# A change to a kernel

A Trainium2 kernel in raw Bass for eight cores. Each change is traced through the code before it is run; then its result is given, and at the end why.

## The inputs

From the reference program:

~~~python
kernel_name = 'mk_seq_preln_d1_jaxref_2048_12f9f8'
def setup_inputs(seed: int = 0):
    np.random.seed(seed)
    _w = jnp.asarray
    def _L0_attn_setup():
        import jax, jax.numpy as jnp
        import numpy as np
        D_MODEL = 2048
        NUM_HEADS = 32
        NUM_KV_HEADS = 8
        HEAD_DIM = D_MODEL // NUM_HEADS
        KV_DIM = NUM_KV_HEADS * HEAD_DIM
        key = jax.random.key(seed)
        ks = jax.random.split(key, 9)
        s = 1.0 / np.sqrt(D_MODEL)
        x = jax.random.normal(ks[0], (4, 1024, D_MODEL), dtype=jnp.float32)
        Wq = jax.random.uniform(ks[1], (D_MODEL, D_MODEL), jnp.float32, -s, s)
        bq = jax.random.uniform(ks[2], (D_MODEL,), jnp.float32, -s, s)
        Wk = jax.random.uniform(ks[3], (D_MODEL, KV_DIM), jnp.float32, -s, s)
        bk = jax.random.uniform(ks[4], (KV_DIM,), jnp.float32, -s, s)
        Wv = jax.random.uniform(ks[5], (D_MODEL, KV_DIM), jnp.float32, -s, s)
        bv = jax.random.uniform(ks[6], (KV_DIM,), jnp.float32, -s, s)
        Wo = jax.random.uniform(ks[7], (D_MODEL, D_MODEL), jnp.float32, -s, s)
        bo = jax.random.uniform(ks[8], (D_MODEL,), jnp.float32, -s, s)
        return {'x': x, 'Wq': Wq, 'bq': bq, 'Wk': Wk, 'bk': bk, 'Wv': Wv, 'bv': bv, 'Wo': Wo, 'bo': bo}
    _L0_attn_in = _L0_attn_setup()
    def _L0_ffn_setup():
        import jax, jax.numpy as jnp
        import numpy as np
        ZERO_POINT = 128.0
        def _dequant(wq, scale):
            return (wq.astype(jnp.float32) - ZERO_POINT) * scale[:, None]
        key = jax.random.key(seed)
        ks = jax.random.split(key, 7)
        H, I = (2048, 8192)
        B, S = (2, 2048)
        hidden_state = jax.random.normal(ks[0], (B, S, H), dtype=jnp.float32)
        gate_w = jax.random.randint(ks[1], (I, H), 0, 256, dtype=jnp.int32)
        up_w = jax.random.randint(ks[2], (I, H), 0, 256, dtype=jnp.int32)
        down_w = jax.random.randint(ks[3], (H, I), 0, 256, dtype=jnp.int32)
        gate_scale = jax.random.uniform(ks[4], (I,), dtype=jnp.float32) * 0.02
        up_scale = jax.random.uniform(ks[5], (I,), dtype=jnp.float32) * 0.02
        down_scale = jax.random.uniform(ks[6], (H,), dtype=jnp.float32) * 0.02
        return {'hidden_state': hidden_state, 'gate_w': gate_w, 'gate_scale': gate_scale, 'up_w': up_w, 'up_scale': up_scale, 'down_w': down_w, 'down_scale': down_scale}
    _L0_ffn_in = _L0_ffn_setup()
    _d = {
        "L0_attn_x": _L0_attn_in["x"],
        "L0_attn_Wq": _L0_attn_in["Wq"],
        "L0_attn_bq": _L0_attn_in["bq"],
        "L0_attn_Wk": _L0_attn_in["Wk"],
        "L0_attn_bk": _L0_attn_in["bk"],
        "L0_attn_Wv": _L0_attn_in["Wv"],
        "L0_attn_bv": _L0_attn_in["bv"],
        "L0_attn_Wo": _L0_attn_in["Wo"],
        "L0_attn_bo": _L0_attn_in["bo"],
        "L0_ffn_gate_w": _L0_ffn_in["gate_w"],
        "L0_ffn_gate_scale": _L0_ffn_in["gate_scale"],
        "L0_ffn_up_w": _L0_ffn_in["up_w"],
        "L0_ffn_up_scale": _L0_ffn_in["up_scale"],
        "L0_ffn_down_w": _L0_ffn_in["down_w"],
        "L0_ffn_down_scale": _L0_ffn_in["down_scale"],
    }
    _x0 = _d["L0_attn_x"]
    _d["L0_attn_x"] = jax.random.normal(jax.random.fold_in(jax.random.key(seed), 1), (4, 2048, 2048), dtype=_x0.dtype)
    del _x0
    return _d
~~~

## The kernel

This version passes the check below. Parts that the changes do not touch are left out, as marked.

~~~python
import numpy as np
import ml_dtypes
import concourse.bass as bass
import concourse.mybir as mybir
from concourse.bass_utils import run_bass_kernel_spmd
from contextlib import ExitStack
F32 = mybir.dt.float32
BF16 = mybir.dt.bfloat16
I32 = mybir.dt.int32
U8 = mybir.dt.uint8
AF = mybir.ActivationFunctionType
ALU = mybir.AluOpType
AX = mybir.AxisListType
P = 128
D = 2048
S = 2048
TOK = 1024
KVD = 512
NH, NKV, HD = 32, 8, 64
II = 8192
EPS = 1e-5
KB = 1024
ARENA_BYTES = 203 * KB
def _heads_of_pair(pj):
    j2, i = divmod(pj, 4)
    return 8 * j2 + i, 8 * j2 + 4 + i
def build_program():
    nc = bass.Bass("TRN2", target_bir_lowering=False)
    xt = nc.dram_tensor("xt", [S, D], F32, kind="ExternalInput")
    wq = nc.dram_tensor("wq", [16, P, D], F32, kind="ExternalInput")
    wk = nc.dram_tensor("wk", [4, P, D], F32, kind="ExternalInput")
    wv = nc.dram_tensor("wv", [2, P, 4096], F32, kind="ExternalInput")
    wo = nc.dram_tensor("wo", [4, P, II], F32, kind="ExternalInput")
    bq2 = nc.dram_tensor("bq2", [P, 16], F32, kind="ExternalInput")
    bk2 = nc.dram_tensor("bk2", [P, 4], F32, kind="ExternalInput")
    bvb = nc.dram_tensor("bvb", [P, KVD], F32, kind="ExternalInput")
    bob = nc.dram_tensor("bob", [P, D], F32, kind="ExternalInput")
    gwt = nc.dram_tensor("gwt", [32, P, 4096], I32, kind="ExternalInput")
    uwt = nc.dram_tensor("uwt", [32, P, 4096], I32, kind="ExternalInput")
    dwt = nc.dram_tensor("dwt", [32, 512, 1024], I32, kind="ExternalInput")
    gs2 = nc.dram_tensor("gs2", [P, 64], F32, kind="ExternalInput")
    us2 = nc.dram_tensor("us2", [P, 64], F32, kind="ExternalInput")
    dsb_d = nc.dram_tensor("dsb", [P, D], F32, kind="ExternalInput")
    ident_d = nc.dram_tensor("ident", [P, P], BF16, kind="ExternalInput")
    out_d = nc.dram_tensor("out", [TOK, D], F32, kind="ExternalOutput")
    x2d = nc.dram_tensor("x2d", [TOK, D], F32, kind="Internal")
    hmd = nc.dram_tensor("hmd", [12, P, D], BF16, kind="Internal")
    dws = nc.dram_tensor("dws", [32, 512, 1024], BF16, kind="Internal")
    with ExitStack() as ctx:
        def sbuf(name, shape, dtype):
            return ctx.enter_context(nc.sbuf_tensor(name, shape, dtype))
        def psum(name, shape, dtype):
            return ctx.enter_context(nc.psum_tensor(name, shape, dtype))
# ... lines 54 to 56 left out
        def bfv(off, cols):
            return vb[:, off // 2: off // 2 + cols]
        def f32v(off, cols):
            return vf[:, off // 4: off // 4 + cols]
        identb = sbuf("identb", [P, P], BF16)
        bq2b = sbuf("bq2b", [P, 16], F32)
        bk2b = sbuf("bk2b", [P, 4], F32)
# ... lines 64 to 69 left out
        PS_A = psum("PS_A", [P, 1024], F32)
        PS_B = psum("PS_B", [P, 1024], F32)
        PS_C = psum("PS_C", [P, 1024], F32)
        PS_D = psum("PS_D", [P, 1024], F32)
        PS_TR = PS_D.bitcast(BF16)
        def sem(name):
            return ctx.enter_context(nc.semaphore(name))
        def sems(name, n):
            return [sem("%s%d" % (name, i)) for i in range(n)]
        q_ident, q_const, q_bob, q_wv = sem("ident"), sem("const"), sem("bob"), sems("wv", 2)
        q_x, q_wk, q_wq, q_wo = sems("x", 4), sems("wk", 4), sems("wq", 4), sems("wo", 4)
        q_xc, q_x2c = sems("xc", 4), sems("x2c", 4)
        q_xr, q_x2o = sems("xr", 5), sems("x2o", 5)
        q_raw, q_hsp, q_hrl = sems("raw", 4), sem("hsp"), sems("hrl", 3)
        q_dwc, q_ring, q_ds, q_xl = sems("dwc", 2), sems("ring", 13), sems("ds", 2), sems("xl", 2)
        q_prev, q_pret, q_prec = sems("prev", 4), sems("pret", 4), sems("prec", 4)
        q_ox, q_ot, q_ov, q_last = sems("ox", 4), sems("ot", 4), sems("ov", 4), sem("last")
        p_tr, p_v, p_k, p_q = sem("p_tr"), sem("p_v"), sem("p_k"), sem("p_q")
        p_score, p_ctx, p_w, p_wo = sem("p_score"), sem("p_ctx"), sem("p_w"), sem("p_wo")
        p_prod, p_dn = sem("p_prod"), sem("p_dn")
        a_warm, a_ln, a_rstd, a_tr, a_k = (sem("a_warm"), sem("a_ln"), sem("a_rstd"),
                                           sem("a_tr"), sem("a_k"))
        a_exp, a_cen, a_s5, a_gate = sem("a_exp"), sem("a_cen"), sem("a_s5"), sem("a_gate")
        a_dcen, a_dt = sem("a_dcen"), sem("a_dt")
        v_eps, v_st, v_mv, v_norm, v_val, v_q = (sem("v_eps"), sem("v_st"), sem("v_mv"),
                                                 sem("v_norm"), sem("v_val"), sem("v_q"))
        v_ctu, v_sum, v_rec, v_nm = sem("v_ctu"), sem("v_sum"), sem("v_rec"), sem("v_nm")
        v_w, v_wst, v_x2, v_x2st = sem("v_w"), sem("v_wst"), sem("v_x2"), sem("v_x2st")
        v_tr7, v_xs = sem("v_tr7"), sem("v_xs")
        v_ws, v_bw, v_bv, v_bv2 = sem("v_ws"), sem("v_bw"), sem("v_bv"), sem("v_bv2")
        v_t11, v_t22, v_hm = sem("v_t11"), sem("v_t22"), sem("v_hm")
        v_wf, v_xf = sem("v_wf"), sem("v_xf")
        v_d0v, v_d1x, v_d1t, v_d2v, v_d2t = (sem("v_d0v"), sem("v_d1x"), sem("v_d1t"),
                                             sem("v_d2v"), sem("v_d2t"))
        v_d2e, v_d3x, v_d3t, v_d3y = sem("v_d2e"), sem("v_d3x"), sem("v_d3t"), sem("v_d3y")
        v_scl, v_fin, v_finv, v_fint = sem("v_scl"), sem("v_fin"), sem("v_finv"), sem("v_fint")
        g_ones, g_join, g_bo = sem("g_ones"), sem("g_join"), sem("g_bo")
        HT_KB = {0: 82, 1: 0, 2: 66, 3: 130}
        def HT(b, c):
            return bfv((HT_KB[b] + c) * KB, 512)
        def HT_all(b):
            return bfv(HT_KB[b] * KB, 16 * 512).rearrange("p (c n) -> p c n", c=16)
        def KT(j2):
            return bfv((16 + 4 * j2) * KB, 2048)
        def V128(t):
            return bfv((32 + 2 * t) * KB, 1024)
        def CTXT(qh, dc):
            return bfv((66 + 16 * qh + dc) * KB, 512)
        def WK(m):
            return bfv((98 + 4 * m) * KB, D)
        WV = bfv(114 * KB, II).rearrange("p (h c n) -> p h c n", h=2, c=16)
        def WQ(i):
            return bfv((130 + 4 * (i % 4)) * KB, D)
        XT_KB = [146, 154, 170, 178]
        def XT(g):
            return f32v(XT_KB[g % 4] * KB, D)
        def HB(g):
            return bfv((186 + 4 * (g % 3)) * KB, D)
        def PT(n):
            return bfv((146 + 2 * (n % 8)) * KB, 1024)
        def QT(grp, i):
            return bfv(((162, 166, 198)[grp % 3] + i) * KB, 512)
        def CTU(h):
            return f32v((170 + 2 * (h % 4)) * KB, 512)
        def REC(h):
            return f32v((178 + 2 * (h % 2)) * KB, 512)
        BOB = f32v(182 * KB, D)
        def XC(w):
            return f32v((190 + 2 * (w % 4)) * KB, 512)
        def half(ps, i):
            return ps[:, (i % 2) * 512:(i % 2) * 512 + 512]
        CT_BANK = half(PS_D, 0)
        FILL_BANK = half(PS_D, 1)
        def blk(kb, cols=512):
            return bfv(kb * KB, cols)
        WO_KB = {0: 98, 1: 114, 2: 98, 3: 114}
        WO2 = [bfv(kb * KB, II) for kb in (0, 130, 98, 114)]
        XR_KB = {0: 16, 4: 24, 1: 56, 2: 40, 5: 170, 3: 16, 6: 24, 7: 16}
        XRS = {0: 0, 4: 1, 1: 2, 2: 3, 5: 4, 3: 0, 6: 1, 7: 0}
        XR_N = {0: 16, 4: 16, 1: 16, 2: 16, 5: 16, 3: 32, 6: 32, 7: 48}
        X2O_N = {4: 16, 5: 16, 6: 32, 7: 16}
        def XR(tm):
            return f32v(XR_KB[tm] * KB, D)
        def HB2(i):
            return bfv((198, 146)[i % 2] * KB, D)
        XS_KB = {4: 32, 3: 40, 6: 48, 7: 56, 1: 150}
        def XS(j):
            return bfv(XS_KB[j] * KB, 4096)
        def xsv(j):
            return XS(j).rearrange("p (c n) -> p c n", c=8)
        RAW_KB = [190, 98, 106, 114]
        def RAW(i):
            return bfv((182 if i == 1 else RAW_KB[i % 4]) * KB, 4096)
        SUM_KB = [158, 122]
        SUM_IDX = {5: 0, 1: 1, 2: 2, 7: 3, 6: 4}
        def SUM(i, j):
            return bfv((SUM_KB[i % 2] + 2 * SUM_IDX[j]) * KB, 1024)
        def WT(s):
            return f32v((132 + 4 * s) * KB, 512)
        def VT(s):
            return f32v((134 + 4 * s) * KB, 512)
        GS_IDX = {11: 0, 12: 1, 21: 2, 22: 3}
        def GSL(j):
            return bfv((140 + GS_IDX[j]) * KB, 512)
        PSALL = [PS_A, PS_B, PS_C, PS_D]
        PS3 = [PS_C, PS_B, PS_A]
        def BK(i):
            return PSALL[i // 2][:, (i % 2) * 512:(i % 2) * 512 + 512]
        H2_KB = {(0, 0): 66, (1, 0): 74, (0, 1): 82, (1, 1): 90}
        def B_(hh, th):
            return bfv(H2_KB[(hh, th)] * KB, 4096).rearrange("p (c n) -> p c n", c=8)
# ... lines 181 to 192 left out
        RG_KB = [190, 192, 194, 196, 98, 100, 102, 104, 114, 120, 130, 94, 96]
        GRP_BANKS = {"E": [6, 7, 0, 1], "D": [2, 3, 4, 5]}
        STEPS = list(range(6, 16)) + list(range(6))
        WS = {11: 0, 12: 1, 21: 2, 22: 3}
        def RG(r):
            return bfv(RG_KB[r] * KB, 1024)
        def WF(f):
            return bfv((106 + 2 * f) * KB, 1024)
        def XF(f):
            return bfv((166, 168, 116, 118)[f] * KB, 1024)
        def T_(i):
            return f32v((122 + 2 * i) * KB, 512)
        def V_(i):
            return f32v((132 + 2 * i) * KB, 512)
        def DS(n):
            return f32v((140 + 2 * n) * KB, 512)
        def X2P(i):
            return f32v((66 + 2 * i) * KB, 512)
        def XL(i):
            return f32v((90 + 2 * i) * KB, 512)
        def XT4(i):
            return XL(i) if i < 2 else f32v((166, 168)[i - 2] * KB, 512)
        def gb(g, i):
            return BK(GRP_BANKS[g][i])
        def xhm(p, m, k):
            return blk(hm_used[p][(k - 1) * 2 + m - 1])
        ORDER = [8, 9, 10, 11, 12, 13, 14, 15, 0, 1, 2, 3, 4, 5, 6, 7]
        def trdst(g, h):
            b, bt = divmod(ORDER[g], 4)
            return HT_all(b)[:, h * 8:(h + 1) * 8, bt * P:(bt + 1) * P]
        def tr_half(h):
            return PS_TR[:, h * 1024:(h + 1) * 1024].rearrange("p (c n) -> p c n", c=8)
        units = [(qh, pj, qq) for qh in range(2) for pj in range(16) for qq in range(2)]
        FILL = [("Q", k) for k in range(1, 24)]
        k_, w_ = 24, 0
        for c_ in "QQWQQWWQWQWQWQWWWWWWWWWW":
            if c_ == "Q":
                FILL.append(("Q", k_))
                k_ += 1
            else:
                FILL.append(("W", w_))
                w_ += 1
        share = {}
        for i_ in range(23):
            share[i_] = list(range(1 + i_ * 127 // 23, 1 + (i_ + 1) * 127 // 23))
        for i_ in range(24):
            share[23 + i_] = list(range(128 + i_ * 128 // 24, 128 + (i_ + 1) * 128 // 24))
        def ctx_steps(k):
            n = [2 * k - 3, 2 * k - 2]
            if n[1] % 8 == 0:
                n = n[:1]
            if n[0] % 8 == 1:
                n = [n[0] - 1] + n
            return [m for m in n if 0 <= m < 512]
        def sum_steps(k):
            return [m for n in ctx_steps(k) if n % 4 == 3 for m in range(n - 3, n + 1)]
        FILL_AT = {}
        for i_, ks in share.items():
            left = 16
            w8 = [{1: 3.4, 3: 3.4}.get(len(ctx_steps(k)), 2.4 if sum_steps(k) else 4.4)
                  for k in ks]
            for j_, k in enumerate(ks):
                c_ = round(left * w8[j_] / sum(w8[j_:]))
                FILL_AT[k] = (i_, 16 - left, 16 - left + c_)
                left -= c_
        WO_AT = {}
        def place(pieces, at, step):
            for piece in pieces:
                while at in WO_AT:
                    at += 1
                WO_AT[at] = piece
                at += step
        w_end = {FILL[i_][1]: ks[-1] for i_, ks in share.items() if FILL[i_][0] == "W"}
        q_end = {FILL[i_][1]: ks[-1] for i_, ks in share.items() if FILL[i_][0] == "Q"}
        place([(0, 0, 98, c_) for c_ in range(16)], 16, 4)
        place([(1, 1, 114, c_) for c_ in range(16)], 80, 4)
        place([(2, 2, 98, c_) for c_ in range(16)], w_end[3], 2)
        place([(3, 3, 114, c_) for c_ in range(16)], w_end[7], 1)
        place([(4, 0, 0, c_) for c_ in range(16)], q_end[31], 1)
        place([(5, 1, 130, c_) for c_ in range(16)], q_end[31] + 1, 1)
        last_of_tile = {ks[-1] for ks in share.values()}
        DIV_AT, todo = {}, []
        for k in range(258):
            todo += [(m // 8, part) for m in sum_steps(k) if m % 8 == 7 for part in range(2)]
            if todo and k not in last_of_tile:
                DIV_AT[k] = todo.pop(0)
        DIV_END = todo
        def fill_begins(k, kind):
            if k in FILL_AT and FILL_AT[k][1] == 0 < FILL_AT[k][2]:
                if FILL[FILL_AT[k][0]][0] == kind:
                    return FILL[FILL_AT[k][0]][1]
            return None
        def fill_ends(k, kind):
            if k in FILL_AT and FILL_AT[k][1] < FILL_AT[k][2] == 16:
                if FILL[FILL_AT[k][0]][0] == kind:
                    return FILL[FILL_AT[k][0]][1]
            return None
        SEQ = [0, 1, 4, 2, 5, 3, 6, 7]
        def n_tr2(tm, h):
            return 32 + 2 * SEQ.index(tm) + h + 1
        PROD_ORDER = (5, 4, 1, 3, 2, 7, 6)
        PRODS = ([(0, 4), (1, 4)] + [(0, j) for j in PROD_ORDER if j != 4]
                 + [(1, j) for j in PROD_ORDER if j != 4]
                 + [(u, j) for u in range(2, 64) for j in PROD_ORDER])
        PROD_NO = {prod: i + 1 for i, prod in enumerate(PRODS)}
        def n_prod(u, j):
            return PROD_NO[(u, j)]
        def n_ws(i, j):
            return 5 * i + (5, 1, 2, 7, 6).index(j) + 1
        def n_hid(p, pos):
            return 4 * p + (12, 21, 11, 22).index(pos) + 1
        N_XS = {4: 12, 1: 17, 3: 18, 7: 19, 6: 20}
        PROD_X = {5: (11, 12, ALU.add), 1: (11, 22, ALU.add), 3: (11, 0, None),
                  7: (12, 22, ALU.subtract), 6: (21, 11, ALU.subtract),
                  2: (21, 22, ALU.add), 4: (22, 0, None)}
        SLOTS = [((("E", 5), ("D", 1)), (22, 11)),
# ... lines 309 to 311 left out
        G = [(nu, sl, st) for nu in range(2) for sl in range(4) for st in range(16)]
        NG = len(G)
        LOADS = [(g, qt) for g, (nu, sl, st) in enumerate(G) for qt in SLOTS[sl][1]]
        LOAD_NO = {load: i for i, load in enumerate(LOADS)}
        def ring_of(g, qt):
            return LOAD_NO[(g, qt)] % 13
        def n_ring(g, qt):
            return 16 * (LOAD_NO[(g, qt)] // 13 + 1)
# ... lines 320 to 338 left out
        def down_order(g):
            nu, sl, st = G[g]
            return SLOTS[sl][0][::-1] if (sl, st) == (2, 15) else SLOTS[sl][0]
        def in_tail(g):
            return G[g][0] == 1 and G[g][1] == 3 and G[g][2] >= 12
# ... lines 344 to 351 left out
        def last_step(nu, sl):
            return (nu * 4 + sl) * 16 + 15
        XSEQ = [(i, 0, 1) for i in range(4)]
# ... lines 355 to 358 left out
        FORMS_AT = {-1: [0]}
# ... lines 360 to 368 left out
        def out_tile(tm, nu, n):
            c = nu * 1024 + n * 512
            return out_d[tm * P:(tm + 1) * P, c:c + 512]
        def x2_part(tm, nu, n):
            c = nu * 1024 + n * 512
            return x2d[tm * P:(tm + 1) * P, c:c + 512]
        def tensor_program(e):
            def transposes(src, h):
                for c in range(8):
                    c8 = h * 8 + c
                    t = e.transpose(PS_TR[:, h * 1024 + c * P:h * 1024 + (c + 1) * P],
                                    src[:, c8 * P:(c8 + 1) * P], identb[:])
                t.then_inc(p_tr, 1)
            def transpose_tile(g):
                if g == 0:
                    e.wait_ge(q_ident, 16)
                e.wait_ge(v_norm, g + 1)
                for h in range(2):
                    if g:
                        e.wait_ge(a_tr, 2 * (g - 1) + h + 1)
                    transposes(HB(g), h)
            def values(g):
                b, bt = divmod(ORDER[g], 4)
                if g >= 2:
                    e.wait_ge(v_val, g - 1)
                e.wait_ge(a_tr, 2 * g + 2)
                if g == 0:
                    for h in range(2):
                        e.wait_ge(q_wv[h], 16)
                        for c in range(16):
                            m = e.matmul(PS_A[:, h * 256:(h + 1) * 256],
                                         HT(b, c)[:, bt * P:(bt + 1) * P], WV[:, h, c, :],
                                         start=(c == 0), stop=(c == 15))
                else:
                    for c in range(16):
                        m = e.matmul(half(PS_A, g).rearrange("p (h n) -> p h n", h=2),
                                     HT(b, c)[:, bt * P:(bt + 1) * P], WV[:, :, c, :],
                                     start=(c == 0), stop=(c == 15))
                m.then_inc(p_v, 1)
            def keys(i):
                b, m = ORDER[4 * (i // 4)] // 4, i % 4
                if i < 4:
                    e.wait_ge(q_wk[m], 16)
                e.wait_ge(a_tr, 2 * (4 * (i // 4) + 3) + 2)
                if i >= 2:
                    e.wait_ge(a_k, i - 1)
                for c in range(16):
                    t = e.matmul(half(PS_B, i), WK(m)[:, c * P:(c + 1) * P], HT(b, c),
                                 start=(c == 0), stop=(c == 15))
                t.then_inc(p_k, 1)
            def queries(k, ps, c0, c1, cols):
                if c0 == 0:
                    e.wait_ge(q_wq[k % 4], 64 * (k // 4 + 1))
                for c in range(c0, c1):
                    for r in range(0, P, cols):
                        m = e.matmul(ps[r:r + cols, :],
                                     WQ(k)[:, c * P + r:c * P + r + cols],
                                     HT(k // 16, c), start=(c == 0), stop=(c == 15))
                if c1 == 16:
                    m.then_inc(p_q, 1)
            transpose_tile(0)
            values(0)
            for g in range(16):
                if g + 1 < 16:
                    transpose_tile(g + 1)
                if g:
                    values(g)
                if g >= 4:
                    keys(g - 4)
            for i in range(12, 16):
                keys(i)
            queries(0, half(PS_C, 0), 0, 16, P)
            def scores(n):
                u, st = divmod(n, 8)
                qh, pj, qq = units[u]
                j2, i = divmod(pj, 4)
                grp = u // 8
                ps = (PS_A, PS_B, PS_C)[n % 3]
                if n == 0:
                    e.wait_ge(v_val, 16)
                    e.wait_ge(a_k, 16)
                if n >= 3:
                    e.wait_ge(a_exp, n - 2)
                if st == 0 and qq == 0:
                    e.wait_ge(v_q, 4 * grp + i + 1)
                for k2 in range(2):
                    kc = 2 * st + k2
                    for hh in range(2):
                        r = slice(64 * hh, 64 * hh + 64)
                        m = e.matmul(ps[:, hh * 512 + k2 * 256:hh * 512 + k2 * 256 + 256],
                                     KT(j2)[r, kc * P:(kc + 1) * P],
                                     QT(grp, i)[r, qq * 256:qq * 256 + 256],
                                     start=True, stop=True)
                m.then_inc(p_score, 1)
            def context(n):
                u, st = divmod(n, 8)
                j2 = units[u][1] // 4
                if n == 0:
                    e.wait_ge(g_ones, 1)
# ... lines 468 to 470 left out
                for k2 in range(2):
                    for d in range(2):
                        for hh in range(2):
                            c = hh * 512 + k2 * 256
                            r = 64 * d + 32 * hh
                            v = (2 * j2 + hh) * P + 32 * d
                            e.matmul(CT_BANK[r:r + 32, 0:256],
                                     V128(2 * st + k2)[:, v:v + 32],
                                     PT(n)[:, c:c + 256], start=(st == 0 and k2 == 0),
                                     stop=(st == 7 and k2 == 1), skip_group_check=True)
            def softmax_sums(n):
                u, st = divmod(n, 8)
                for k2 in range(2):
                    for hh in range(2):
                        c = hh * 512 + k2 * 256
                        r = 64 * k2 + 32 * hh
                        m = e.matmul(CT_BANK[r:r + 32, 256:512],
                                     V128(2 * st + k2)[:, 64:96], PT(n)[:, c:c + 256],
                                     start=False, stop=(st == 7), skip_group_check=True)
                m.then_inc(p_ctx, 1)
            def fill_bank_free(f):
                if f == 0:
                    e.wait_ge(a_tr, 32)
                elif FILL[f - 1][0] == "Q":
                    e.wait_ge(v_q, FILL[f - 1][1] + 1)
                else:
                    e.wait_ge(v_w, FILL[f - 1][1] + 1)
            def project(w, c0, c1):
                n, tm = divmod(w, 4)
                if c0 == 0:
                    e.wait_ge(q_wo[n], 256)
                    e.wait_ge(v_nm, 64)
                for dc in range(c0, c1):
                    for r in range(0, P, 32):
                        m = e.matmul(FILL_BANK[r:r + 32, :],
                                     CTXT(0, dc)[:, tm * P + r:tm * P + r + 32],
                                     bfv(WO_KB[n] * KB, II)[:, dc * 512:(dc + 1) * 512],
                                     start=(dc == 0), stop=(dc == 15))
                if c1 == 16:
                    m.then_inc(p_w, 1)
            for k in range(258):
# ... lines 512 to 518 left out
                if k in FILL_AT:
                    f, c0, c1 = FILL_AT[k]
                    kind, t = FILL[f]
                    if c0 == 0 < c1:
                        fill_bank_free(f)
                    if c1 > c0 and kind == "Q":
                        queries(t, FILL_BANK, c0, c1, 32)
                    elif c1 > c0:
                        project(t, c0, c1)
            def project_part(tm, h, dcs):
                for dc in dcs:
                    for n in range(2):
                        m = e.matmul(PS3[(2 * (tm - 4) + h) % 3][:, n * 512:n * 512 + 512],
                                     CTXT(1, dc)[:, (tm - 4) * P:(tm - 3) * P],
                                     WO2[2 * h + n][:, dc * 512:(dc + 1) * 512],
                                     start=(dc == 0), stop=(dc == 15))
                return m
            def project_tile(tm, h):
                if 2 * (tm - 4) + h > 2:
                    e.wait_ge(v_x2, 2 * (tm - 4) + h - 2)
                project_part(tm, h, range(16)).then_inc(p_wo, 1)
            def transpose_tile2(tm):
                i = SEQ.index(tm)
                e.wait_ge(v_norm, 16 + i + 1)
                for h in range(2):
                    if i:
                        e.wait_ge(a_tr, n_tr2(SEQ[i - 1], h))
                    else:
                        e.wait_ge(v_w, 16)
                        e.wait_ge(v_ctu, 64)
                    transposes(HB2(i), h)
# ... lines 550 to 585 left out
            def factor_w(u, j):
                if j == 3:
                    return RAW(u)[:, 0:1024]
                if j == 4:
                    return RAW(u)[:, 3072:4096]
                return SUM(u, j)
            def factor_x(j, c):
                if j == 2:
                    return blk(66 + c)
                if j == 5:
                    return blk(90 + c)
                return XS(j)[:, c * 512:(c + 1) * 512]
            def product(u, j, bank, first):
                if u == 0 and j in N_XS:
                    e.wait_ge(v_xs, N_XS[j])
                w = factor_w(u, j)
                for c in range(8):
                    m = e.matmul(BK(bank), w[:, c * P:(c + 1) * P], factor_x(j, c),
                                 start=(first and c == 0), stop=(c == 7),
                                 skip_group_check=not first)
                m.then_inc(p_prod, 1)
# ... lines 607 to 707 left out
        def scalar_program(e):
            def rstd(k):
                s = mv[k % 8]
                e.wait_ge(v_mv, k + 1)
                e.activation(s[:, 2:3], s[:, 1:2], AF.Ln, bias=epsb[:],
                             scale=1.0).then_inc(a_ln, 1)
                e.wait_ge(a_ln, k + 1)
                e.activation(s[:, 3:4], s[:, 2:3], AF.Exp, bias=0.0,
                             scale=-0.5).then_inc(a_rstd, 1)
            def evict_tile(g):
                for h in range(2):
                    e.wait_ge(p_tr, 2 * g + h + 1)
                    e.activation(trdst(g, h), tr_half(h), AF.Copy, bias=0.0,
                                 scale=1.0).then_inc(a_tr, 1)
            def evict_keys(i):
                b, m = ORDER[4 * (i // 4)] // 4, i % 4
                if i == 0:
                    e.wait_ge(q_const, 32)
                e.wait_ge(p_k, i + 1)
                e.activation(KT(m)[:, b * 512:(b + 1) * 512], half(PS_B, i), AF.Identity,
                             bias=bk2b[:, m:m + 1], scale=1.0).then_inc(a_k, 1)
            e.wait_ge(v_eps, 1)
            e.activation(mv[7][:, 2:3], epsb[:], AF.Ln, bias=0.0,
                         scale=1.0).then_inc(a_warm, 1)
            rstd(0)
            evict_tile(0)
            rstd(1)
            rstd(2)
            for g in range(16):
                if g + 1 < 16:
                    evict_tile(g + 1)
                if g + 3 < 16:
                    rstd(g + 3)
                if g >= 4:
                    evict_keys(g - 4)
            for i in range(12, 16):
                evict_keys(i)
            for n in range(512):
                if n == 0:
                    e.wait_ge(v_norm, 16)
                e.wait_ge(p_score, n + 1)
                e.activation(PT(n), (PS_A, PS_B, PS_C)[n % 3][:], AF.Exp, bias=0.0,
                             scale=0.125).then_inc(a_exp, 1)
            def evict_tile2(tm):
                for h in range(2):
                    e.wait_ge(p_tr, n_tr2(tm, h))
                    e.activation(B_(h, tm // 4)[:, :, (tm % 4) * P:(tm % 4 + 1) * P],
                                 tr_half(h), AF.Copy, bias=0.0, scale=1.0).then_inc(a_tr, 1)
            def center(i, q):
                if q == (3 if i == 1 else 0):
                    e.wait_ge(q_raw[i % 4], 16 * (i // 4 + 1))
                v = RAW(i)[:, q * 1024:(q + 1) * 1024]
                e.activation(v, v, AF.Copy, bias=-128.0, scale=1.0).then_inc(a_cen, 1)
# ... lines 761 to 781 left out
            def gate(p, pos, isub, src):
                if p > 0:
                    e.wait_ge(v_hm, n_hid(p - 1, pos))
                e.activation(GSL(pos), src, AF.Silu, bias=0.0,
                             scale=gs2b[:, 2 * p + isub:2 * p + isub + 1]).then_inc(a_gate, 1)
            for u in range(64):
                p, up = divmod(u, 2)
                bd, be = 3 * up + 1, 3 * up + 2
                W, V = WT(up), VT(up)
# ... lines 791 to 817 left out
            def form_free(g, grp):
                if wf_before[(g, grp)] is None:
                    e.wait_ge(p_prod, n_prod(62, 6))
                else:
                    e.wait_ge(p_dn, n_dn[wf_before[(g, grp)] + (3,)])
            def centred(g, qt, dst, c, grp=None):
                e.wait_ge(q_ring[ring_of(g, qt)], n_ring(g, qt))
                if grp is not None:
                    form_free(g, grp)
                e.activation(dst, RG(ring_of(g, qt)), AF.Copy, bias=c,
                             scale=1.0).then_inc(a_dcen, 1)
            def centre_forms(g):
                sl = G[g][1]
                if sl == 0:
                    centred(g, 22, WF(wf_at[(g, "E")]), -128.0, "E")
                    centred(g, 11, RG(ring_of(g, 11)), -128.0)
                elif sl == 1:
                    centred(g, 21, RG(ring_of(g, 21)), -256.0)
                elif sl == 2:
                    centred(g, 12, RG(ring_of(g, 12)), -128.0)
                    centred(g, 11, WF(wf_at[(g, "D")]), -128.0, "D")
# ... lines 839 to 850 left out
        def vector_program(e):
            def normalise(k, dst, src, s):
                e.wait_ge(a_rstd, k + 1)
                e.tensor_scalar(dst, src, s[:, 0:1], s[:, 3:4], ALU.subtract,
                                ALU.mult).then_inc(v_norm, 1)
            def statistics(g):
                e.wait_ge(q_x[g % 4], 16 * (g // 4 + 1))
                for c in range(4):
                    e.bn_stats(bns[g % 8][:, c * 6:(c + 1) * 6],
                               XT(g)[:, c * 512:(c + 1) * 512]).then_inc(v_st, 1)
                e.wait_ge(v_st, 4 * g + 4)
                e.bn_aggr(mv[g % 8][:, 0:2], bns[g % 8][:]).then_inc(v_mv, 1)
            def normalise_tile(g):
                if g >= 3:
                    e.wait_ge(p_tr, 2 * (g - 3) + 2)
                normalise(g, HB(g), XT(g), mv[g % 8])
            def evict_values(g):
                if g == 0:
                    e.wait_ge(q_const, 32)
                e.wait_ge(p_v, g + 1)
                e.tensor_add(
                    V128(ORDER[g]).rearrange("p (k n) -> p k n", k=8)[:, :, 0:64],
                    half(PS_A, g).rearrange("p (k n) -> p k n", k=8),
                    bvbb.rearrange("p (k n) -> p k n", k=8)).then_inc(v_val, 1)
            def evict_queries(k, ps):
                e.wait_ge(p_q, k + 1)
                if k == 0:
                    e.wait_ge(q_const, 80)
                e.tensor_scalar_add(QT(k // 4, k % 4), ps,
                                    bq2b[:, k % 16:k % 16 + 1]).then_inc(v_q, 1)
# ... lines 881 to 889 left out
                if g + 2 < 16:
                    normalise_tile(g + 2)
                if g + 3 < 16:
                    statistics(g + 3)
            evict_values(15)
            evict_queries(0, half(PS_C, 0))
            def copy_context(u):
                e.wait_ge(p_ctx, 8 * u + 8)
                if u >= 4:
                    e.wait_ge(v_nm, 2 * (u - 4) + 2)
                e.tensor_copy(CTU(u), CT_BANK).then_inc(v_ctu, 1)
            def divide(u, part):
                qh, pj, qq = units[u]
                if part == 0:
                    e.wait_ge(v_ctu, u + 1)
# ... lines 905 to 913 left out
                for r in (0, 64):
                    e.tensor_mul(CTXT(qh, pj)[r:r + 64, qq * 256:qq * 256 + 256],
                                 CTU(u)[r:r + 64, 0:256],
                                 REC(u)[0:64, 256:512]).then_inc(v_nm, 1)
            def join_projection(w):
                n, tm = divmod(w, 4)
                e.wait_ge(p_w, w + 1)
                e.wait_ge(g_bo, w + 1)
                e.tensor_tensor(XC(w), FILL_BANK, XC(w), ALU.add).then_inc(v_w, 1)
                e.wait_ge(v_w, w + 1)
                e.bn_stats(bns[tm][:, n * 6:(n + 1) * 6], XC(w)).then_inc(v_wst, 1)
            for k in range(258):
                for m in sum_steps(k):
                    if m % 8 == 7:
                        copy_context(m // 8)
                if fill_ends(k, "Q") is not None:
                    evict_queries(fill_ends(k, "Q"), FILL_BANK)
                if fill_ends(k, "W") is not None:
                    join_projection(fill_ends(k, "W"))
                if k in DIV_AT:
                    divide(*DIV_AT[k])
            for u, part in DIV_END:
                divide(u, part)
            def aggregate(tm):
                e.bn_aggr(mv[tm][:, 0:2], bns[tm][:]).then_inc(v_mv, 1)
            def normalise_tile2(tm):
                i = SEQ.index(tm)
                if tm < 4:
                    e.wait_ge(q_xr[XRS[tm]], XR_N[tm])
                if i >= 2:
                    e.wait_ge(p_tr, n_tr2(SEQ[i - 2], 1))
                normalise(16 + tm, HB2(i), XR(tm), mv[tm])
# ... lines 946 to 974 left out
            def x_sum4(tm):
                c = slice(tm * P, (tm + 1) * P)
                e.wait_ge(a_tr, n_tr2(tm, 1))
                e.tensor_tensor(xsv(4)[:, :, c], B_(1, 0)[:, :, c], B_(0, 0)[:, :, c],
                                ALU.subtract).then_inc(v_xs, 1)
            def weight_sum(i, j):
                qa, qb, op = {5: (0, 1, ALU.add), 1: (0, 3, ALU.add), 2: (2, 3, ALU.add),
                              7: (1, 3, ALU.subtract), 6: (2, 0, ALU.subtract)}[j]
                e.wait_ge(a_cen, 4 * i + 4)
                if i >= 2:
                    e.wait_ge(p_prod, n_prod(i - 2, j))
                r = RAW(i)
                e.tensor_tensor(SUM(i, j), r[:, qa * 1024:(qa + 1) * 1024],
                                r[:, qb * 1024:(qb + 1) * 1024], op).then_inc(v_ws, 1)
# ... lines 989 to 1032 left out
            def hidden(p, pos, isub, th, src):
                e.wait_ge(a_gate, n_hid(p, pos))
                if pos == 12 and p == 0:
                    for tm in (4, 5, 6, 7):
                        e.wait_ge(q_x2o[XRS[tm]], X2O_N[tm])
                if pos == 12 and p >= 12:
                    e.wait_ge(q_hsp, 192)
                e.scalar_tensor_tensor(blk(hm_made[p][isub * 2 + th]), src,
                                       us2b[:, 2 * p + isub:2 * p + isub + 1], GSL(pos),
                                       ALU.mult, ALU.mult).then_inc(v_hm, 1)
            def form_free(g, grp):
                if wf_before[(g, grp)] is None:
                    e.wait_ge(p_prod, n_prod(62, 6))
                else:
                    e.wait_ge(p_dn, n_dn[wf_before[(g, grp)] + (3,)])
            def weight_form(g, grp, qa, qb, op):
                e.tensor_tensor(WF(wf_at[(g, grp)]), RG(ring_of(g, qa)),
                                qb, op).then_inc(v_wf, 1)
# ... lines 1051 to 1092 left out
            for u in range(64):
                p, up = divmod(u, 2)
                ba, bd, be = 3 * up, 3 * up + 1, 3 * up + 2
                W, V = WT(up), VT(up)
# ... lines 1097 to 1139 left out
            def add_residual(k, view):
                e.wait_ge(q_xl[k % 2], 16 * (k // 2 + 1))
                e.tensor_tensor(view, view, XL(k % 2), ALU.add).then_inc(v_fin, 1)
# ... lines 1143 to 1241 left out
        def sync_program(e):
            def load_x(g):
                if g >= 4:
                    e.wait_ge(v_norm, g - 3)
                e.dma_start(XT(g), xt[ORDER[g] * P:(ORDER[g] + 1) * P, :]
                            ).then_inc(q_x[g % 4], 16)
# ... lines 1248 to 1253 left out
            e.dma_start(bvbb[:], bvb[:]).then_inc(q_const, 16)
            e.dma_start(bk2b[:], bk2[:]).then_inc(q_const, 16)
            for g in range(4, 16):
                load_x(g)
# ... lines 1258 to 1263 left out
            def join_bias(j):
                tm, n = 4 + j // 4, j % 4
                rows, cols = slice(tm * P, (tm + 1) * P), slice(n * 512, (n + 1) * 512)
                if j >= 4:
                    e.wait_ge(q_x2c[n], 16 * (j // 4))
                e.dma_start(XC(j), xt[rows, cols]).then_inc(q_xc[n], 16)
                e.wait_ge(g_join, j + 1)
                e.dma_start(x2d[rows, cols], XC(j)).then_inc(q_x2c[n], 16)
            def load_xc(w):
                n, tm = divmod(w, 4)
                e.wait_ge(q_x2c[tm], 16 * (4 + n))
                e.dma_start(XC(w), xt[tm * P:(tm + 1) * P, n * 512:(n + 1) * 512]
                            ).then_inc(q_xc[tm], 16)
# ... lines 1277 to 1314 left out
            def store_x2(tm, n):
                e.wait_ge(v_x2, n)
                e.dma_start(x2d[tm * P:(tm + 1) * P, :], XR(tm)).then_inc(q_x2o[XRS[tm]], 16)
# ... lines 1318 to 1329 left out
            def ring_free(i):
                g, qt = LOADS[i]
                sl = G[g][1]
                if (sl, qt) in ((0, 22), (2, 11)):
                    e.wait_ge(a_dcen, n_dcen[(g, qt)])
                elif (sl, qt) in ((1, 12), (2, 12)):
                    e.wait_ge(v_wf, n_wf[(g, "E")])
                else:
                    e.wait_ge(v_wf, n_wf[(g, "D")])
# ... lines 1339 to 1388 left out
        def gpsimd_program(e):
            def load_wq(k, c):
                s = slice(c * 512, c * 512 + 512)
                e.dma_start(WQ(k)[:, s], wq[k % 16, :, s]).then_inc(q_wq[k % 4], 16)
            def load_wo(i, n, kb, c):
                s = slice(c * 512, c * 512 + 512)
                e.dma_start(bfv(kb * KB, II)[:, s], wo[n, :, s]).then_inc(q_wo[i % 4], 16)
            def load_raw(i):
                e.dma_start(RAW(i), (gwt if i % 2 == 0 else uwt)[i // 2, :, :]
                            ).then_inc(q_raw[i % 4], 16)
# ... lines 1399 to 1403 left out
            for m in range(4):
                e.dma_start(WK(m), wk[m, :, :]).then_inc(q_wk[m], 16)
            e.wait_ge(p_k, 8)
            for k in range(4):
                for c in range(4):
# ... lines 1409 to 1411 left out
            for k in range(258):
                t = fill_ends(k, "Q")
                if t is not None and t + 4 < 32:
                    coming += [(t + 4, c) for c in range(4)]
                if k and (coming or k in WO_AT):
                    e.wait_ge(p_score, min(2 * k, 512))
                if coming:
                    t, c = coming.pop(0)
                    if c == 0:
                        e.wait_ge(p_q, t - 3)
                    load_wq(t, c)
                if k in WO_AT:
                    i, n, kb, c = WO_AT[k]
                    if c == 0 and i in (2, 3):
                        e.wait_ge(p_w, 4 * i - 4)
                    if c == 0 and i in (4, 5):
                        e.wait_ge(p_q, 32)
                    load_wo(i, n, kb, c)
                if k < 128 and k % 8 == 5:
                    j = k // 8
# ... lines 1432 to 1436 left out
                w = fill_begins(k, "W")
                if w is not None:
                    n, tm = divmod(w, 4)
                    e.wait_ge(q_xc[tm], 16 * (4 + n + 1))
# ... lines 1441 to 1459 left out
            def load_ds(nu, n):
                c = nu * 1024 + n * 512
                e.dma_start(DS(n), dsb_d[:, c:c + 512]).then_inc(q_ds[n], 16)
            def load_xl(k):
                e.dma_start(XL(k % 2), x2_part(*XSEQ[k])).then_inc(q_xl[k % 2], 16)
            def finished(k, view, done):
                e.wait_ge(v_fin, k + 1)
                if k + 2 < len(XSEQ):
                    load_xl(k + 2)
                e.dma_start(out_tile(*XSEQ[k]), view).then_inc(done, 16)
# ... lines 1470 to 1508 left out
            def _(e):
                tensor_program(e)
            @block.vector
            def _(e):
                vector_program(e)
            @block.scalar
            def _(e):
                scalar_program(e)
            @block.sync
            def _(e):
                sync_program(e)
            @block.gpsimd
            def _(e):
                gpsimd_program(e)
    return nc
_cache = {}
def _get_program():
    if "p" not in _cache:
        _cache["p"] = build_program()
    return _cache["p"]
# ... lines 1529 to 1573 left out
        b, half = divmod(c, 2)
# ... lines 1575 to 1581 left out
def kernel(**inputs):
    nc = _get_program()
    in_maps = make_in_maps(inputs)
    res = run_bass_kernel_spmd(nc, in_maps, core_ids=list(range(8)))
    out = np.empty((4, S, D), np.float32)
    for c in range(8):
        b, half = divmod(c, 2)
        out[b, half * TOK:(half + 1) * TOK] = res.results[c]["out"]
    return out
~~~

## The check

Each version is built for the chip and then run in the instruction-level simulator with its race detector on. The run must end, and the outputs must be finite and agree with the reference within bounds. A version can fail by a data race, a semaphore race, a deadlock, NaN or inf, wrong values, a read of memory that it has not written, or a refusal by the build. The simulator fills memory that was never written with NaN and refuses most reads of bytes that still belong to an earlier tile. The race detector takes semaphore waits and drains, with what follows from them, as order. Queue order serves between TensorE's matmuls and transposes, except in the row-tile case below; on another engine it does not order a compute instruction's write after an earlier compute instruction's read, whatever the distance. It also counts as data races, when nothing orders them, two engines on one PSUM bank and 32-partition quadrant, reads included; two matmuls from different row tiles of one tiling mode into one bank and quadrant; and two Pool instructions in which different Q7 cores both read or both write the same 16 partitions, the cores being counted from each operand's start partition. A wait on an engine's compute instruction covers its earlier compute instructions. Most reads of SBUF or PSUM bytes last written under another tensor's name are refused, padding included.

## Change 1, to the kernel above

~~~diff
--- before.py
+++ after.py
@@ -94,6 +94,7 @@
         v_eps, v_st, v_mv, v_norm, v_val, v_q = (sem("v_eps"), sem("v_st"), sem("v_mv"),
                                                  sem("v_norm"), sem("v_val"), sem("v_q"))
         v_ctu, v_sum, v_rec, v_nm = sem("v_ctu"), sem("v_sum"), sem("v_rec"), sem("v_nm")
+        v_k = sem("v_k")
         v_w, v_wst, v_x2, v_x2st = sem("v_w"), sem("v_wst"), sem("v_x2"), sem("v_x2st")
         v_tr7, v_xs = sem("v_tr7"), sem("v_xs")
         v_ws, v_bw, v_bv, v_bv2 = sem("v_ws"), sem("v_bw"), sem("v_bv"), sem("v_bv2")
@@ -223,20 +224,21 @@
         def tr_half(h):
             return PS_TR[:, h * 1024:(h + 1) * 1024].rearrange("p (c n) -> p c n", c=8)
         units = [(qh, pj, qq) for qh in range(2) for pj in range(16) for qq in range(2)]
-        FILL = [("Q", k) for k in range(1, 24)]
-        k_, w_ = 24, 0
-        for c_ in "QQWQQWWQWQWQWQWWWWWWWWWW":
+        KEYS_LATE = [(m_, b_) for m_ in (1, 2, 3) for b_ in (0, 1)]
+        FILL, k_, w_, l_ = [], 1, 0, 0
+        for c_ in "QQQKKQQQKQKQQQKQKQQQQQQQQQQQQ" + "QQWQQWQQWQQWWWWWWWWWWWWW":
             if c_ == "Q":
                 FILL.append(("Q", k_))
                 k_ += 1
+            elif c_ == "K":
+                FILL.append(("K", l_))
+                l_ += 1
             else:
                 FILL.append(("W", w_))
                 w_ += 1
         share = {}
-        for i_ in range(23):
-            share[i_] = list(range(1 + i_ * 127 // 23, 1 + (i_ + 1) * 127 // 23))
-        for i_ in range(24):
-            share[23 + i_] = list(range(128 + i_ * 128 // 24, 128 + (i_ + 1) * 128 // 24))
+        for i_ in range(53):
+            share[i_] = list(range(1 + i_ * 255 // 53, 1 + (i_ + 1) * 255 // 53))
         def ctx_steps(k):
             n = [2 * k - 3, 2 * k - 2]
             if n[1] % 8 == 0:
@@ -258,18 +260,20 @@
         WO_AT = {}
         def place(pieces, at, step):
             for piece in pieces:
-                while at in WO_AT:
+                while len(WO_AT.get(at, [])) > (at % 3 == 0 and at > 190):
                     at += 1
-                WO_AT[at] = piece
+                WO_AT.setdefault(at, []).append(piece)
                 at += step
         w_end = {FILL[i_][1]: ks[-1] for i_, ks in share.items() if FILL[i_][0] == "W"}
         q_end = {FILL[i_][1]: ks[-1] for i_, ks in share.items() if FILL[i_][0] == "Q"}
-        place([(0, 0, 98, c_) for c_ in range(16)], 16, 4)
-        place([(1, 1, 114, c_) for c_ in range(16)], 80, 4)
-        place([(2, 2, 98, c_) for c_ in range(16)], w_end[3], 2)
+        k_end = [ks[-1] for i_, ks in share.items() if FILL[i_][0] == "K"][-1]
+        place([(1, 1, 114, c_) for c_ in range(16)], 16, 4)
+        place([(0, 0, 98, c_) for c_ in range(16)], k_end, 3)
+        place([(2, 2, 98, c_) for c_ in range(16)], w_end[3], 1)
         place([(3, 3, 114, c_) for c_ in range(16)], w_end[7], 1)
         place([(4, 0, 0, c_) for c_ in range(16)], q_end[31], 1)
         place([(5, 1, 130, c_) for c_ in range(16)], q_end[31] + 1, 1)
+        assert max(WO_AT) < 257
         last_of_tile = {ks[-1] for ks in share.values()}
         DIV_AT, todo = {}, []
         for k in range(258):
@@ -410,10 +414,11 @@
                 if i < 4:
                     e.wait_ge(q_wk[m], 16)
                 e.wait_ge(a_tr, 2 * (4 * (i // 4) + 3) + 2)
-                if i >= 2:
-                    e.wait_ge(a_k, i - 1)
+                n = min(i, 9)
+                if n >= 2:
+                    e.wait_ge(a_k, n - 1)
                 for c in range(16):
-                    t = e.matmul(half(PS_B, i), WK(m)[:, c * P:(c + 1) * P], HT(b, c),
+                    t = e.matmul(half(PS_B, n), WK(m)[:, c * P:(c + 1) * P], HT(b, c),
                                  start=(c == 0), stop=(c == 15))
                 t.then_inc(p_k, 1)
             def queries(k, ps, c0, c1, cols):
@@ -433,11 +438,10 @@
                     transpose_tile(g + 1)
                 if g:
                     values(g)
-                if g >= 4:
+                if 4 <= g <= 12:
                     keys(g - 4)
-            for i in range(12, 16):
-                keys(i)
             queries(0, half(PS_C, 0), 0, 16, P)
+            keys(12)
             def scores(n):
                 u, st = divmod(n, 8)
                 qh, pj, qq = units[u]
@@ -446,11 +450,15 @@
                 ps = (PS_A, PS_B, PS_C)[n % 3]
                 if n == 0:
                     e.wait_ge(v_val, 16)
-                    e.wait_ge(a_k, 16)
+                    e.wait_ge(a_k, 9)
+                if n == 2:
+                    e.wait_ge(a_k, 10)
                 if n >= 3:
                     e.wait_ge(a_exp, n - 2)
                 if st == 0 and qq == 0:
                     e.wait_ge(v_q, 4 * grp + i + 1)
+                    if qh == 0 and j2 and i == 0:
+                        e.wait_ge(v_k, 2 * j2)
                 for k2 in range(2):
                     kc = 2 * st + k2
                     for hh in range(2):
@@ -491,10 +499,21 @@
             def fill_bank_free(f):
                 if f == 0:
                     e.wait_ge(a_tr, 32)
+                elif FILL[f - 1][0] == "K":
+                    e.wait_ge(v_k, FILL[f - 1][1] + 1)
                 elif FILL[f - 1][0] == "Q":
                     e.wait_ge(v_q, FILL[f - 1][1] + 1)
                 else:
                     e.wait_ge(v_w, FILL[f - 1][1] + 1)
+            def late_keys(t, c0, c1):
+                m, b = KEYS_LATE[t]
+                for c in range(c0, c1):
+                    for r in range(0, P, 32):
+                        k = e.matmul(FILL_BANK[r:r + 32, :],
+                                     WK(m)[:, c * P + r:c * P + r + 32], HT(b, c),
+                                     start=(c == 0), stop=(c == 15))
+                if c1 == 16:
+                    k.then_inc(p_k, 1)
             def project(w, c0, c1):
                 n, tm = divmod(w, 4)
                 if c0 == 0:
@@ -523,6 +542,8 @@
                         fill_bank_free(f)
                     if c1 > c0 and kind == "Q":
                         queries(t, FILL_BANK, c0, c1, 32)
+                    elif c1 > c0 and kind == "K":
+                        late_keys(t, c0, c1)
                     elif c1 > c0:
                         project(t, c0, c1)
             def project_part(tm, h, dcs):
@@ -720,11 +741,11 @@
                     e.activation(trdst(g, h), tr_half(h), AF.Copy, bias=0.0,
                                  scale=1.0).then_inc(a_tr, 1)
             def evict_keys(i):
-                b, m = ORDER[4 * (i // 4)] // 4, i % 4
+                b, m, n = ORDER[4 * (i // 4)] // 4, i % 4, min(i, 9)
                 if i == 0:
                     e.wait_ge(q_const, 32)
-                e.wait_ge(p_k, i + 1)
-                e.activation(KT(m)[:, b * 512:(b + 1) * 512], half(PS_B, i), AF.Identity,
+                e.wait_ge(p_k, n + 1)
+                e.activation(KT(m)[:, b * 512:(b + 1) * 512], half(PS_B, n), AF.Identity,
                              bias=bk2b[:, m:m + 1], scale=1.0).then_inc(a_k, 1)
             e.wait_ge(v_eps, 1)
             e.activation(mv[7][:, 2:3], epsb[:], AF.Ln, bias=0.0,
@@ -738,10 +759,9 @@
                     evict_tile(g + 1)
                 if g + 3 < 16:
                     rstd(g + 3)
-                if g >= 4:
+                if 4 <= g <= 12:
                     evict_keys(g - 4)
-            for i in range(12, 16):
-                evict_keys(i)
+            evict_keys(12)
             for n in range(512):
                 if n == 0:
                     e.wait_ge(v_norm, 16)
@@ -893,6 +913,11 @@
                     statistics(g + 3)
             evict_values(15)
             evict_queries(0, half(PS_C, 0))
+            def evict_late_keys(t):
+                m, b = KEYS_LATE[t]
+                e.wait_ge(p_k, 10 + t + 1)
+                e.tensor_scalar_add(KT(m)[:, b * 512:(b + 1) * 512], FILL_BANK,
+                                    bk2b[:, m:m + 1]).then_inc(v_k, 1)
             def copy_context(u):
                 e.wait_ge(p_ctx, 8 * u + 8)
                 if u >= 4:
@@ -928,6 +953,8 @@
                         copy_context(m // 8)
                 if fill_ends(k, "Q") is not None:
                     evict_queries(fill_ends(k, "Q"), FILL_BANK)
+                if fill_ends(k, "K") is not None:
+                    evict_late_keys(fill_ends(k, "K"))
                 if fill_ends(k, "W") is not None:
                     join_projection(fill_ends(k, "W"))
                 if k in DIV_AT:
@@ -1420,8 +1447,9 @@
                     if c == 0:
                         e.wait_ge(p_q, t - 3)
                     load_wq(t, c)
-                if k in WO_AT:
-                    i, n, kb, c = WO_AT[k]
+                for i, n, kb, c in WO_AT.get(k, []):
+                    if c == 0 and i == 0:
+                        e.wait_ge(p_k, 16)
                     if c == 0 and i in (2, 3):
                         e.wait_ge(p_w, 4 * i - 4)
                     if c == 0 and i in (4, 5):
~~~

### Trace

1. The hunks in order.
 - A new semaphore `v_k`.
 - `FILL` becomes one 53-tile string of Q, K and W, with `KEYS_LATE` for m=1..3, b=0,1. `share` spreads the tiles evenly over k=1..255.
 - `WO_AT` holds lists, with two pieces allowed at multiples of 3 above 190. WO1 now starts at 16 and WO0 at `k_end`. An assert bounds the last slot.
 - `keys` maps i to `n = min(i, 9)` for the PS_B half and the `a_k` wait. Early keys are i=0..8, then `keys(12)` after `queries(0, ...)`.
 - `scores` waits `a_k` 9 at n=0, `a_k` 10 at n=2, and `v_k` `2 * j2` at each new j2.
 - `fill_bank_free` waits for FILL_BANK (PS_D upper half); `late_keys` works on it and increments `p_k`.
 - The ScalarE `evict_keys` is renumbered to ten evictions. The VectorE `evict_late_keys` writes KT.
 - The Pool loop iterates the lists, and WO0 waits `p_k` 16.

2. Are all sixteen key tiles still made? `ORDER` starts 8..15, 0..7, so i=0..3 is b=2, i=4..7 is b=3, i=8 is (m=0, b=0) and i=12 is (m=0, b=1). The late list covers (1,0), (1,1), (2,0), (2,1), (3,0), (3,1). The total is 10 + 6, and `e.wait_ge(p_k, 10 + t + 1)` fits.

3. The tile string. The first part has 23 Q and 6 K, the second 8 Q and 16 W: 31 Q, 6 K and 16 W make 53. K tiles sit at f=3, 4, 8, 10, 14, 16. Tile f covers k from 1+255f//53, so K1 ends at k=24, K3 at 52 and K5 at 81. Scores need j2=1 at k about 32, j2=2 at 64 and j2=3 at 96. The `v_k` waits 2, 4 and 6 are met in time, so this adds no deadlock.

4. Do late keys read live bytes? HT(0) is at 82..98 KB, HT(1) at 0..16 KB, WK at 98..114 KB. CTXT(1, ·) takes 82..98 KB only from unit 32, about k=129, after K5. WO0 overwrites WK after `e.wait_ge(p_k, 16)`, which is K5's increment. `bk2b` on VectorE is behind the `q_const` 80 wait in `evict_queries(0, ...)`. FILL_BANK passes from tile to tile through `v_k`, `v_q` and `v_w`. The operands close.

5. QT reuse. Q12 (slot 162) is evicted near k=86, after the slot's last scores at k=31. Q28 (slot 166) is evicted near k=173, after k=159. The Trainium skill's tensor engine page says matmuls complete in program order, so `p_q` also covers those earlier score matmuls.

6. The PS_B handover at the start of scores. `keys(12)` has n=9 and writes `half(PS_B, 9)`, columns 512..1023. ScalarE reads it in `evict_keys(12)`: `e.wait_ge(p_k, n + 1)` is `p_k` 10, then the activation increments `a_k` to 10. Which wait keeps scores out of that bank until the read is done?
 - scores(0) uses PS_A and waits `a_k` 9, meaning i=8 is evicted (PS_B lower half).
 - scores(1) uses `(PS_A, PS_B, PS_C)[n % 3]` = PS_B. With hh=1 and k2=0 it writes from column 512, the bank holding the keys of i=12.
 - For n=1, `if n == 0`, `if n == 2` and `if n >= 3` all miss, and `st == 0` is false. scores(1) has no wait at all.
 - The `a_k` 10 wait is at scores(2). It protects KT columns 512.. (kc=4,5), not the bank.

7. Could an inherited wait order it? TensorE's last waits before scores(1) are `v_val` 16, `a_k` 9 and `v_q` 1. `v_val` and `v_q` come from VectorE: `evict_values(15)` waits on `p_v`, `evict_queries(0, ...)` on `p_q`. Neither follows from the tenth ScalarE eviction, and `a_k` 9 precedes it. Before the change, `a_k` 16 at n=0 covered every key eviction. The opening lines of the k loop are left out, but the change does not touch them, and an `a_exp`-based wait there would need the exponential of scores(0), queued on ScalarE behind `evict_keys(12)`. Is such a wait placed before scores(1)? The first context step comes at k=1 (`ctx_steps(1)` keeps n=0), while scores run about two per k: Pool's `p_score` wait is `2 * k`. scores(1) therefore belongs to k=0, ahead of it.

8. Result of step 6: TensorE writes PS_B's upper bank while ScalarE may still be reading it, in all four quadrants. The Trainium skill's PSUM page states that such a same-bank, same-quadrant meeting of two engines is a collision. Here it is also an unordered write after read: scores(1) may replace the keys of b=1, m=0 before they are copied.

9. Remaining places: WO slots. Q31 is f=39, ending at k=192; W3 ends at 197 and W7 at 216. WO4 takes 192..196, then 198, 201, 204, 207, 210, 213..216, 219, 222. WO5 takes 195, 213, 225, 228, 231 and 232..242. The assert below 257 holds.

10. Semaphore `q_wo[1]`, shared by WO1 and WO5. W4 is f=41, whose PE wait `q_wo[1]` 256 is at k=198. In the old string W4 came before Q31, so `p_q` 32 put WO5 after that wait. Now Q31 precedes W4, and WO5's first piece goes out at Pool k=195 after only `p_q` 32 and `p_score` 390. Could its 16 stand in for an unfinished WO1 piece? Pool has no wait on `q_wo[1]` itself before that piece, so this is perhaps a second, later fault of the semaphore kind.

11. Weighing. Step 6 is met right at the start of attention. It depends on no counter coincidence: scores(1) has no path to the tenth `a_k`. Step 10 comes far later in the run. The forecast is a data race on PS_B between `scores(1)` and `evict_keys(12)`.

Verdict before the run: it fails with a data race (chance of passing: 4 in 100).

### Result

The version failed with a data race.

~~~text
PsumBankConflict: PSUM bank conflict (core 0): Activation READ(PS_B) and the earlier PE WRITE(PS_B) both use PSUM bank 3, partitions 0-31, and nothing orders them: the earlier instruction is PE instruction #712 and engine Activation is only synchronized with PE instructions through #704.
Prior Instruction I-862 :  PE Matmult out=[dt.float32@PS_B_set+768:[[1024, 128], [1, 256]]] in=[dt.bfloat16@arena_set+6734848:[[103936, 64], [1, 256]], dt.bfloat16@arena_set+6660480:[[103936, 64], [1, 128]]] start_tensor_calc=True stop_tensor_calc=True tile_size=(64, 128) tile_position=(64, 0)  update:S[p_score]++1
Current Instruction I-25904 : ACT Activation out=[dt.bfloat16@arena_set+8704:[[103936, 128], [1, 512]]] in=[dt.float32@PS_B_set+512:[[1024, 128], [1, 512]], dt.float32@bk2b_set:[[4, 128], [1, 1]], 1, 0] func=ActivationFunctionType.Identity  update:S[a_k]++1
~~~

## Trying a fix

Steps 6 and 7 found this fault. PE instruction I-862 is the half of `scores(1)` that writes `PS_B` from column 768, in bank 3. The ACT read at `PS_B` column 512, output KT(0) columns 512 to 1023, is `evict_keys(12)`. The `a_k` 10 wait belongs at n=1. A wait on step 10's `q_wo[1]` is added too.

~~~diff
--- before.py
+++ after.py
@@ -452,5 +452,5 @@
                     e.wait_ge(v_val, 16)
                     e.wait_ge(a_k, 9)
-                if n == 2:
+                if n == 1:
                     e.wait_ge(a_k, 10)
                 if n >= 3:
@@ -1455,4 +1455,5 @@
                     if c == 0 and i in (4, 5):
                         e.wait_ge(p_q, 32)
+                        e.wait_ge(q_wo[i % 4], 256)
                     load_wo(i, n, kb, c)
                 if k < 128 and k % 8 == 5:
~~~

`scores(1)` now starts after the tenth key eviction, which needs only `keys(12)`, earlier in the TensorE queue, so no cycle arises, and n=2 inherits the wait. Pool sees all sixteen WO1 pieces land before WO5 adds to `q_wo[1]`, so W4's wait for 256 cannot be filled early. Those pieces are issued by k=76, so Pool cannot block itself. The remaining risk is a left-out wait on `p_k` or `a_k`, or a buffer order that the moved keys no longer give. Chance of passing: 80 in 100.

The patched version passed the check.

The run confirms that the patched version passes; it was not run on a chip. Waiting for `a_k` 10 at n=1 cures the fault and gives up the overlap of `scores(1)` with the tenth eviction. Raising the wait at n=0 to 10 would also serve. The cause's "the half of `scores(1)`" is wrong: I-862 is one of its four matmuls, k2=1 and hh=1. This run does not show that the added `q_wo` wait is needed.

## Why change 1 failed

The rule that decides the case is that two engines on one PSUM bank and quadrant need an order between them, reads included. It comes from the message and the PSUM page of the Trainium skill. In the old code `a_k` 16 before `scores(0)` covered every key eviction.

A chip would be harmed: the PSUM page reports a collision error and wrong reads, and the scores could overwrite keys before they are copied.

The trace in hindsight. The forecast was right, and step 6 decided it. Step 7 leaned on left-out lines opening the k loop; the failing run settles that nothing there orders the pair.

One detail of step 7 is false. `ctx_steps(1)` starts from -1 and 0, drops the 0 because `n[1] % 8 == 0`, and returns nothing; n=0 first appears in `ctx_steps(2)`, so the first context step comes at k=2. That is later still, so the conclusion of step 7 stands.

Step 10's possible second fault, on `q_wo[1]`, is not borne out by a run. The failing run stopped earlier, and the patched version carries a wait there.

To carry over. When an evicted tile moves next to a phase that reuses its PSUM bank, find the first instruction of that phase on another engine that reads or writes the bank in the same quadrants. Check that a wait at it or earlier in its engine's order, not a later one, covers the eviction.
